# A change to a kernel

A Trainium2 kernel in Tile. Each change is traced through the code before it is run; then its result is given, and at the end why.

## The reference

~~~python
import numpy as np
import jax
import jax.numpy as jnp
def _softmax(x, axis=-1):
    return jax.nn.softmax(x, axis=axis)
def _gelu(x):
    return jax.nn.gelu(x, approximate=True)
def _silu(x):
    return jax.nn.silu(x)
def _sigmoid(x):
    return jax.nn.sigmoid(x)
def _layernorm(x, axis=-1, eps=1e-05):
    m = jnp.mean(x, axis=axis, keepdims=True)
    v = jnp.var(x, axis=axis, keepdims=True)
    return (x - m) / jnp.sqrt(v + eps)
def _scatter_add(tgt, idx, src, axis=0):
    return tgt.at[idx].add(src)
def _segment_sum(src, seg, n):
    return jax.ops.segment_sum(src, seg, n)
kernel_name = 'mk_adaln_d1_jaxref_r8_be4a76'
def setup_inputs(seed: int=0):
    np.random.seed(seed)
    _w = jnp.asarray
    def _L0_attn_setup():
        import jax, jax.numpy as jnp
        import numpy as np
        def _prefix_scan_causal(x, a):
            def combine(c1, c2):
                a1, x1 = c1
                a2, x2 = c2
                return (a2 * a1, a2 * x1 + x2)
            _, h = jax.lax.associative_scan(combine, (a, x), axis=1)
            return h
        key = jax.random.key(seed)
        ks = jax.random.split(key, 4)
        B, S, D = (8, 512, 128)
        scale = 1.0 / np.sqrt(D)
        x = jax.random.normal(ks[0], (B, S, D), dtype=jnp.float32)
        Wg = jax.random.normal(ks[1], (D, D), dtype=jnp.float32) * scale
        Wv = jax.random.normal(ks[2], (D, D), dtype=jnp.float32) * scale
        Wd = jax.random.normal(ks[3], (D, D), dtype=jnp.float32) * scale
        bg = jnp.zeros((D,), jnp.float32)
        bv = jnp.zeros((D,), jnp.float32)
        bd = jnp.full((D,), 1.0, jnp.float32)
        return {'x': x, 'Wg': Wg, 'bg': bg, 'Wv': Wv, 'bv': bv, 'Wd': Wd, 'bd': bd}
    _L0_attn_in = _L0_attn_setup()
    def _L0_ffn_setup():
        import jax, jax.numpy as jnp
        import numpy as np
        D, H, O, E, TOPK = (128, 512, 128, 8, 2)
        B, L = (2, 256)
        ROUTE_SCALE = 1.0
        key = jax.random.key(seed)
        ks = jax.random.split(key, 7)
        gb = float(np.sqrt(6.0 / (E + D)))
        return {'x': jax.random.normal(ks[0], (B, L, D), dtype=jnp.float32), 'gate_w': jax.random.uniform(ks[1], (E, D), jnp.float32, -gb, gb), 'gate_b': jnp.zeros((E,), jnp.float32), 'w1': jax.random.normal(ks[2], (E, D, H), jnp.float32) * 0.02, 'b1': jnp.zeros((E, H), jnp.float32), 'w2': jax.random.normal(ks[3], (E, H, O), jnp.float32) * 0.02, 'b2': jnp.zeros((E, O), jnp.float32)}
    _L0_ffn_in = _L0_ffn_setup()
    _L0_c = _w((lambda *s: np.random.randn(*s).astype(np.float32) * 0.05)(32, 128))
    _L0_wmod = _w((lambda *s: np.random.randn(*s).astype(np.float32) * 0.05)(128, 6 * 128) * 128 ** (-0.5))
    _d = {'L0_attn_x': _L0_attn_in['x'], 'L0_attn_Wg': _L0_attn_in['Wg'], 'L0_attn_bg': _L0_attn_in['bg'], 'L0_attn_Wv': _L0_attn_in['Wv'], 'L0_attn_bv': _L0_attn_in['bv'], 'L0_attn_Wd': _L0_attn_in['Wd'], 'L0_attn_bd': _L0_attn_in['bd'], 'L0_ffn_gate_w': _L0_ffn_in['gate_w'], 'L0_ffn_gate_b': _L0_ffn_in['gate_b'], 'L0_ffn_w1': _L0_ffn_in['w1'], 'L0_ffn_b1': _L0_ffn_in['b1'], 'L0_ffn_w2': _L0_ffn_in['w2'], 'L0_ffn_b2': _L0_ffn_in['b2'], 'L0_c': _L0_c, 'L0_wmod': _L0_wmod}
    _x0 = _d['L0_attn_x']
    _d['L0_attn_x'] = jax.random.normal(jax.random.fold_in(jax.random.key(seed), 1), (32, 256, 128), dtype=_x0.dtype)
    del _x0
    return _d
def reference(L0_attn_x, L0_attn_Wg, L0_attn_bg, L0_attn_Wv, L0_attn_bv, L0_attn_Wd, L0_attn_bd, L0_ffn_gate_w, L0_ffn_gate_b, L0_ffn_w1, L0_ffn_b1, L0_ffn_w2, L0_ffn_b2, L0_c, L0_wmod):
    def _L0_attn_ref(x, Wg, bg, Wv, bv, Wd, bd):
        import jax, jax.numpy as jnp
        import numpy as np
        def _prefix_scan_causal(x, a):
            def combine(c1, c2):
                a1, x1 = c1
                a2, x2 = c2
                return (a2 * a1, a2 * x1 + x2)
            _, h = jax.lax.associative_scan(combine, (a, x), axis=1)
            return h
        g = jax.nn.sigmoid(jnp.einsum('bsd,ed->bse', x, Wg) + bg)
        a = jax.nn.sigmoid(jnp.einsum('bsd,ed->bse', x, Wd) + bd)
        v = jnp.einsum('bsd,ed->bse', x, Wv) + bv
        h = _prefix_scan_causal((1.0 - a) * v, a)
        return h * g
    def _L0_ffn_ref(x, gate_w, gate_b, w1, b1, w2, b2):
        import jax, jax.numpy as jnp
        import numpy as np
        D, H, O, E, TOPK = (128, 512, 128, 8, 2)
        B, L = (2, 256)
        ROUTE_SCALE = 1.0
        Bb, Ll, Dd = x.shape
        N = Bb * Ll
        x_flat = x.reshape(N, Dd)
        logits = x_flat @ gate_w.T + gate_b
        probs = jax.nn.softmax(logits * ROUTE_SCALE, axis=-1)
        topk_vals, topk_idx = jax.lax.top_k(probs, TOPK)
        dense_gate = jnp.zeros((N, E), probs.dtype).at[jnp.arange(N)[:, None], topk_idx].set(topk_vals)
        h = jax.nn.relu(jnp.einsum('nd,edh->neh', x_flat, w1) + b1)
        y = jnp.einsum('neh,eho->neo', h, w2) + b2
        out_flat = jnp.einsum('ne,neo->no', dense_gate, y)
        return out_flat.reshape(Bb, Ll, O)
    x = L0_attn_x
    mod = (_silu(L0_c) @ L0_wmod).reshape(L0_c.shape[0], 6, 1, -1)
    sa, ca, ga, sb, cb, gb = (mod[:, 0], mod[:, 1], mod[:, 2], mod[:, 3], mod[:, 4], mod[:, 5])
    ga = (2 * (ga >= 0) - 1) * jnp.maximum(jnp.abs(ga), 0.25)
    gb = (2 * (gb >= 0) - 1) * jnp.maximum(jnp.abs(gb), 0.25)
    h = _layernorm(x, axis=-1) * (1 + ca) + sa
    x = x + ga * _L0_attn_ref(h, L0_attn_Wg, L0_attn_bg, L0_attn_Wv, L0_attn_bv, L0_attn_Wd, L0_attn_bd)
    h = _layernorm(x, axis=-1) * (1 + cb) + sb
    x = x + gb * _L0_ffn_ref(h, L0_ffn_gate_w, L0_ffn_gate_b, L0_ffn_w1, L0_ffn_b1, L0_ffn_w2, L0_ffn_b2)
    return x
_drawn_inputs = setup_inputs
def setup_inputs(seed=0):
    import zlib
    import numpy as np
    out = dict(_drawn_inputs(seed))
    spreads = {'L0_attn_bg': (0.0, 0.8),
     'L0_attn_bv': (0.0, 0.632),
     'L0_attn_bd': (1.0, 0.6),
     'L0_ffn_gate_b': (0.0, 0.8),
     'L0_ffn_b1': (0.0, 0.8),
     'L0_ffn_b2': (0.0, 0.612)}
    factors = {'L0_ffn_gate_w': 3.684, 'L0_ffn_w1': 6.886, 'L0_ffn_w2': 5.409}
    for name, (base, spread) in spreads.items():
        noise = np.random.default_rng([zlib.crc32(name.encode()), seed]).standard_normal(out[name].shape)
        drawn = base * np.exp(spread * noise) if base else spread * noise
        out[name] = jnp.asarray(drawn.astype(out[name].dtype))
    for name, factor in factors.items():
        out[name] = (out[name] * factor).astype(out[name].dtype)
    return out
~~~

## The kernel

This version passes the check below.

~~~python
from contextlib import ExitStack, nullcontext
import concourse.bass as bass
import concourse.tile as tile
from concourse import mybir
from concourse._compat import with_exitstack
from concourse.masks import make_identity
F32 = mybir.dt.float32
F32R = mybir.dt.float32r
BF16 = mybir.dt.bfloat16
I32 = mybir.dt.int32
U32 = mybir.dt.uint32
AF = mybir.ActivationFunctionType
ALU = mybir.AluOpType
AX = mybir.AxisListType
WAIT = mybir.DependencyInfo(mybir.DependencyClass.Sync, mybir.DependencyReason.DATA)
P = 128
T = 4
BLK = 256
TAKE = (2, 3, 4, 5, 6, 7, 8, 10, 12)
CUT = 9
HEAD = "n0|m0 n1|r0 m1 n2|R0 r1 m2 n3|R1 r2 m3 n4|R2 r3 m4 n5"
LATE = 3
XE = 3
EARLY = 3
PW = 3
AHEAD = (0, 200, 300, 400)
BACK = 2
SKIP = 8
HA = 53
YTB = 8
CLAG = 3
HALF = 15
LN1G = {**{s: 1 for s in range(12)}, 12: 2, 14: 2}
@with_exitstack
def adaln_moe(ctx: ExitStack, tc: tile.TileContext, x, Wg, bg, Wv, bv, Wd, bd,
              gate_w, gate_b, w1, b1, w2, b2, c, wmod, out):
    nc = tc.nc
    NB, S, D = x.shape
    E, _, H = w1.shape
    NH = H // P
    N = NB * S
    ST = T * P
    NS = N // ST
    BPS = ST // S
    JB = T // BPS
    K = 2
    CAP = N + BLK
    NJ = BLK // P
    RW = D + 2
    xf = x.rearrange("b s d -> (b s) d")
    of = out.rearrange("b s d -> (b s) d")
    cp = ctx.enter_context(tc.tile_pool(name="cp", bufs=1))
    dp = ctx.enter_context(tc.tile_pool(name="dp", bufs=1, space=bass.MemoryType.DRAM))
    wk = ctx.enter_context(tc.tile_pool(name="wk", bufs=2))
    bk = ctx.enter_context(tc.tile_pool(name="bk", bufs=3))
    psa = ctx.enter_context(tc.tile_pool(name="psa", bufs=1, space=bass.MemoryType.PSUM))
    psb = ctx.enter_context(tc.tile_pool(name="psb", bufs=1, space=bass.MemoryType.PSUM))
    ct = cp.tile([NB, D], F32, name="ct")
    nc.scalar.dma_start(ct, c)
    xa = cp.tile([P, NS, T, D], F32, name="xa")
    def load_x(s):
        nc.sync.dma_start(xa[:, s], xf[s * ST:(s + 1) * ST].rearrange("(t p) d -> p t d", p=P))
    load_x(0)
    wm = cp.tile([P, 6 * D], F32, name="wm")
    nc.sync.dma_start(wm, wmod)
    rows = cp.tile([P, D], F32, name="rows")
    nc.vector.memset(rows, 0.0)
    for i, b in enumerate((bg, bv, bd)):
        nc.scalar.dma_start(rows[i:i + 1, :], b.rearrange("(o d) -> o d", o=1))
    wls = cp.tile([P, 3, D], F32, name="wls")
    for i, w in enumerate((Wg, Wv, Wd)):
        nc.sync.dma_start(wls[:, i], w)
    nc.sync.dma_start(rows[3:3 + E * NH, :], b1.rearrange("e (k p) -> (e k) p", p=P))
    nc.sync.dma_start(rows[3 + E * NH:3 + E * NH + E, :], gate_w)
    gbb = cp.tile([P, E], F32, name="gbb")
    b2r = cp.tile([E, D], F32, name="b2r")
    for s in range(1, XE):
        load_x(s)
    ident = cp.tile([P, P], F32, name="ident")
    with tc.high_priority():
        make_identity(nc, ident)
    nc.gpsimd.dma_start(gbb, gate_b.partition_broadcast(P))
    nc.gpsimd.dma_start(b2r, b2)
    ones_f = cp.tile([P, P], F32, name="ones_f")
    nc.vector.memset(ones_f, 1.0)
    ones_b = cp.tile([P, P], BF16, name="ones_b")
    nc.vector.memset(ones_b, 1.0)
    tri = cp.tile([P, P], BF16, name="tri")
    nc.gpsimd.affine_select(tri, ones_b, pattern=[[1, P]], compare_op=ALU.is_gt, fill=0.0, base=0, channel_multiplier=-1)
    ones_r = cp.tile([2, P], F32R, name="ones_r")
    nc.vector.tensor_copy(ones_r, ones_f[0:2, :])
    def iota_f(name, n, step):
        ti = cp.tile([P, n], I32, name=name + "i")
        nc.gpsimd.iota(ti, pattern=[[step, n]], base=0, channel_multiplier=0)
        tf = cp.tile([P, n], F32, name=name)
        nc.vector.tensor_copy(tf, ti)
        return tf
    iota8 = iota_f("iota8", E, 1)
    capc = iota_f("capc", E, CAP)
    def full(s):
        return max(0, -((E * (BLK - 1) - K * (s + 1) * ST) // BLK))
    def touched(s):
        return (K * (s + 1) * ST + E * (BLK - 1)) // BLK
    CLS = [CUT] + list(range(TAKE[-1], NS))
    NC = len(CLS)
    CB = CAP // BLK
    iop_i = cp.tile([P, 1], I32, name="iop_i")
    nc.gpsimd.iota(iop_i, pattern=[[1, 1]], base=0, channel_multiplier=1)
    iop = cp.tile([P, 1], F32, name="iop")
    nc.vector.tensor_copy(iop, iop_i)
    ecb = cp.tile([P, NC, E], F32, name="ecb")
    estep = cp.tile([P, NC, E], F32, name="estep")
    nc.vector.memset(estep, 1.0)
    nc.vector.memset(estep[:, :, E - 1:], float(1 - E))
    nc.vector.memset(estep[:, NC - 1, E - 1:], 0.0)
    for q in range(NC):
        nc.vector.tensor_scalar(ecb[:, q], capc, 1.0 / BLK, None, op0=ALU.mult)
    dst = cp.tile([P, NS * T, K], I32, name="dst")
    nc.gpsimd.iota(dst, pattern=[[P, NS * T], [N, K]], base=0, channel_multiplier=1)
    RSQ = 8.0 / 3.0
    with tc.high_priority():
        th = cp.tile([NB, D], F32, name="th")
        nc.scalar.activation(th, ct, AF.Tanh, scale=0.5)
        sl = cp.tile([NB, D], F32, name="sl")
        nc.vector.scalar_tensor_tensor(sl, th, 1.0, ct, op0=ALU.add, op1=ALU.mult)
        pt = psa.tile([P, 512], F32, tag="pq", name="ptsl")
        nc.tensor.transpose(pt[:, :NB], sl, ident[:NB, :NB])
        sT = cp.tile([P, NB], F32, name="sT")
        nc.vector.tensor_scalar(sT, pt[:, :NB], 0.5, None, op0=ALU.mult)
        pm = psa.tile([P, 512], F32, tag="pq", name="pm")
        for j in range(5):
            nc.tensor.matmul(pm[:, j * NB:(j + 1) * NB], wm[:, j * D:(j + 1) * D], sT, start=True, stop=True)
        sa = cp.tile([P, NB], F32, name="sa")
        nc.vector.tensor_copy(sa, pm[:, 0:NB])
        ca = cp.tile([P, NB], F32, name="ca")
        nc.vector.tensor_scalar(ca, pm[:, NB:2 * NB], 1.0, 1.0 / RSQ, op0=ALU.add, op1=ALU.mult)
        sb = cp.tile([P, NB], F32, name="sb")
        nc.vector.tensor_copy(sb, pm[:, 3 * NB:4 * NB])
        cb = cp.tile([P, NB], F32, name="cb")
        nc.vector.tensor_scalar(cb, pm[:, 4 * NB:5 * NB], 1.0, 1.0 / RSQ, op0=ALU.add, op1=ALU.mult)
        def guarded(dst_ap, src, shape, scale, name):
            g = cp.tile(shape[:1] + [3] + shape[1:], F32, name=name)
            nc.vector.tensor_scalar(g[:, 0], src, 0.0, None, op0=ALU.max)
            nc.vector.tensor_scalar(g[:, 2], src, 0.0, -1.0, op0=ALU.min, op1=ALU.mult)
            nc.vector.scalar_tensor_tensor(g[:, 0], g[:, 0], 0.25, g[:, 2], op0=ALU.max, op1=ALU.max)
            nc.vector.tensor_scalar(g[:, 1], src, 0.0, 2.0 * scale, op0=ALU.is_ge, op1=ALU.mult)
            nc.vector.scalar_tensor_tensor(dst_ap, g[:, 1], -scale, g[:, 0], op0=ALU.add, op1=ALU.mult)
        gq = cp.tile([P, NB], F32, name="gq")
        guarded(gq, pm[:, 2 * NB:3 * NB], [P, NB], 0.25, "gm")
        ngq = cp.tile([P, NB], F32, name="ngq")
        nc.vector.tensor_scalar(ngq, gq, -1.0, None, op0=ALU.mult)
    with tc.high_priority():
        pt = psa.tile([P, 512], F32, tag="pt", name="ptw")
        for i in range(3):
            nc.tensor.transpose(pt[:, i * D:(i + 1) * D], wls[:, i], ident)
        wT = cp.tile([P, 3, D], F32, name="wT")
        nc.vector.tensor_copy(wT.rearrange("p a d -> p (a d)"), pt[:, :3 * D])
        pt = psa.tile([P, 512], F32, tag="pz", name="ptrows", bufs=2)
        nc.tensor.transpose(pt[:, :P], rows, ident)
        cols = cp.tile([P, P], F32, name="cols")
        nc.vector.tensor_copy(cols, pt[:, :P])
        hb = cp.tile([P, 3], F32, name="hb")
        nc.vector.tensor_scalar(hb, cols[:, 0:3], 0.5, None, op0=ALU.mult)
    bvc = cols[:, 1:2]
    gwT = cols[:, 3 + E * NH:3 + E * NH + E]
    O_B1 = 2 * H
    WW = 2 * H + NH
    wd = dp.tile([E, P, WW], F32, name="wd")
    wr = cp.tile([P, E, H], F32, name="wr")
    b2w = cp.tile([K, E, D], F32R, name="b2w")
    b2s = cp.tile([E, 2, D], F32R, name="b2s")
    N3 = 3 * NB
    mr3 = cp.tile([N3, D], BF16, name="mr3")
    sel = cp.tile([N3, NB], BF16, name="sel")
    def late_constants():
        nc.vector.tensor_copy(b2s[:, 0], b2r)
        nc.vector.tensor_tensor(b2s[:, 1], b2r, b2s[:, 0], op=ALU.subtract)
        for h in range(2):
            nc.sync.dma_start(b2w[h:h + 1].bitcast(F32), b2s[:, h].bitcast(F32))
        sT3 = cp.tile([P, 3, NB], F32, name="sT3")
        nc.vector.tensor_copy(sT3, sT.unsqueeze(1).to_broadcast([P, 3, NB]))
        pr = psa.tile([P, 512], F32, tag="pq", name="pr")
        nc.tensor.matmul(pr[:N3, :D], sT3.rearrange("p a b -> p (a b)"), wm[:, 5 * D:], start=True, stop=True)
        mr = cp.tile([N3, D], F32, name="mr")
        guarded(mr, pr[:N3, :D], [N3, D], 1.0, "gr")
        nc.vector.tensor_copy(mr3, mr)
        for i in (1, 2, 2):
            w = slice(i * NB, (i + 1) * NB)
            nc.vector.tensor_tensor(mr[w], mr[w], mr3[w], op=ALU.subtract)
            nc.vector.tensor_copy(mr3[w], mr[w])
        nc.vector.tensor_tensor(sel, ident[:N3, 0:NB], ident[:N3, NB:2 * NB], op=ALU.add)
        nc.vector.tensor_tensor(sel, sel, ident[:N3, 2 * NB:N3], op=ALU.add)
    def stage(e):
        w1s = bk.tile([P, H], F32, tag="hh", name=f"w1s{e}")
        nc.sync.dma_start(w1s, w1[e])
        wh = bk.tile([P, WW], F32, tag="ww", name=f"wh{e}", bufs=5)
        nc.scalar.activation(wh[:, :H].bitcast(F32R), w1s, AF.Copy)
        nc.gpsimd.tensor_tensor(wh[:, H:2 * H].bitcast(F32R), w1s, wh[:, :H], op=ALU.subtract)
        nc.gpsimd.tensor_copy(wh[:, O_B1:], cols[:, 3 + e * NH:3 + (e + 1) * NH])
        nc.sync.dma_start(wd[e], wh)
    reg = dp.tile([E * CAP + BLK, RW], F32, name="reg")
    yd = dp.tile([K * N, D], F32, name="yd")
    base = cp.tile([P, E], F32, name="base0")
    nc.vector.tensor_copy(base, capc)
    done = cp.tile([P, E], F32, name="done0")
    nc.vector.memset(done, 0.0)
    pad = cp.tile([P, NJ, RW], F32, name="pad")
    nc.vector.memset(pad, 0.0)
    padi = cp.tile([P, NJ], I32, name="padi")
    nc.gpsimd.iota(padi, pattern=[[P, NJ]], base=K * N, channel_multiplier=1)
    nc.vector.tensor_copy(pad[:, :, D + 1].bitcast(I32), padi)
    def into_reg(ins, group):
        for g in ("scat", "fill", "rows"):
            tc.declare_no_dep(ins, group=g, reason="rows of other pairs")
        tc.add_to_no_dep_group(group, ins)
    f = nc.sync.dma_start(reg[E * CAP:E * CAP + BLK].rearrange("(t p) d -> p t d", p=P), pad)
    tc.add_to_no_dep_group("fill", f.ins)
    mh = cp.tile([P, T, 1], F32, name="mh")
    nc.vector.memset(mh, -0.5)
    def stats(mv, src, name):
        n = src.shape[1]
        st = wk.tile([P, T, 6], F32, tag=f"st{name[0]}", name=f"st{name}")
        for j in range(n):
            nc.vector.bn_stats(st[:, j], src[:, j])
        for j in range(n):
            nc.vector.bn_aggr(mv[:, j], st[:, j])
    def rsqrt(mv, name, s):
        n = mv.shape[1]
        def t1(nm, dt=F32):
            return wk.tile([P, n, 1], dt, tag=f"{nm}{name[0]}{n}", name=f"{nm}{name}")
        v, y, r = t1("nv"), t1("ny"), t1("nr")
        if s < PW:
            nc.vector.tensor_scalar(v, mv[:, :, 1:2], 1e-5, RSQ ** -2, op0=ALU.add, op1=ALU.mult)
            nc.gpsimd.tensor_tensor(y, v, mh[:, :n], op=ALU.pow)
        else:
            t = t1("nt")
            nc.vector.tensor_scalar(v, mv[:, :, 1:2], 1e-5, None, op0=ALU.add)
            nc.vector.tensor_scalar(y.bitcast(I32), v.bitcast(I32), 1, None, op0=ALU.logical_shift_right)
            nc.vector.tensor_scalar(y.bitcast(I32), y.bitcast(I32), -1.0, float(0x5f3759df), op0=ALU.mult, op1=ALU.add)
            nc.vector.tensor_tensor(t, y, y, op=ALU.mult)
            nc.vector.tensor_tensor(t, t, v, op=ALU.mult)
            nc.vector.scalar_tensor_tensor(t, t, -10.0 / 3.0, t, op0=ALU.add, op1=ALU.mult)
            nc.vector.scalar_tensor_tensor(y, t, 5.0, y, op0=ALU.add, op1=ALU.mult)
            nc.vector.tensor_tensor(t, y, y, op=ALU.mult)
            nc.vector.scalar_tensor_tensor(t, t, -0.5 * RSQ ** -2, v, op0=ALU.mult, op1=ALU.mult)
            nc.vector.scalar_tensor_tensor(y, t, 1.5, y, op0=ALU.add, op1=ALU.mult)
        nc.vector.scalar_tensor_tensor(r, mv[:, :, 0:1], -1.0, y, op0=ALU.mult, op1=ALU.mult)
        return y, r
    ln1 = {}
    def a_norm(s):
        g = LN1G.get(s, 0)
        if g:
            mv = wk.tile([P, g * T, 2], F32, tag=f"mva{g}", name=f"mva{s}")
            for i in range(g):
                stats(mv[:, i * T:(i + 1) * T], xa[:, s + i], f"a{s + i}")
            y, r = rsqrt(mv, f"a{s}", s)
            for i in range(g):
                ln1[s + i] = (y[:, i * T:(i + 1) * T], r[:, i * T:(i + 1) * T])
        y, r = ln1[s]
        xn = wk.tile([P, T, D], F32, tag="xn", name=f"xn{s}")
        for j in range(T):
            last = nc.scalar.activation(xn[:, j], xa[:, s, j], AF.Identity, scale=y[:, j], bias=r[:, j])
        return dict(s=s, xn=xn, last=last)
    def early(s, tag, name, bufs=1):
        if s < EARLY:
            return psb.tile([P, ST], F32, tag=tag, name=name, bufs=bufs)
        return psa.tile([P, ST], F32, tag="pt", name=name)
    def a_mix(a):
        s, xn = a["s"], a["xn"]
        px = early(s, "p1", f"px{s}", 2)
        for j in range(T):
            nc.tensor.transpose(px[:, j * P:(j + 1) * P], xn[:, j], ident)
        h1 = wk.tile([P, ST], F32, tag="h1", name=f"h1{s}")
        for q in range(BPS):
            b = s * BPS + q
            nc.scalar.activation(h1[:, q * S:(q + 1) * S], px[:, q * S:(q + 1) * S], AF.Identity,
                                 scale=ca[:, b:b + 1], bias=sa[:, b:b + 1])
        pz = []
        for i in (2, 1, 0):
            z = psa.tile([P, ST], F32, tag="pz", name=f"pz{s}_{i}", bufs=2)
            nc.tensor.matmul(z, wT[:, i], h1, start=True, stop=True)
            pz.append(z)
            if i == 2:
                ta = wk.tile([P, ST], F32, tag="ta", name=f"ta{s}")
                nc.scalar.activation(ta, z, AF.Tanh, scale=0.5, bias=hb[:, 2:3])
                aa = wk.tile([P, ST], F32, tag="aa", name=f"aa{s}")
                nc.scalar.activation(aa, ta, AF.Copy, scale=0.5, bias=0.5)
                for q in range(BPS):
                    w = slice(q * S, (q + 1) * S)
                    b = s * BPS + q
                    nc.vector.tensor_scalar(ta[:, w], ta[:, w], ngq[:, b:b + 1], gq[:, b:b + 1], op0=ALU.mult, op1=ALU.add)
            elif i == 1:
                nc.vector.scalar_tensor_tensor(ta, z, bvc, ta, op0=ALU.add, op1=ALU.mult)
            else:
                tg = wk.tile([P, ST], F32, tag="tg", name=f"tg{s}")
                a["last"] = nc.scalar.activation(tg, z, AF.Tanh, scale=0.5, bias=hb[:, 0:1])
        hs = wk.tile([P, ST], F32, tag="hs", name=f"hs{s}")
        for q in range(BPS):
            z = slice(q * S, (q + 1) * S)
            nc.vector.tensor_tensor_scan(hs[:, z], aa[:, z], ta[:, z], 0.0, op0=ALU.mult, op1=ALU.add)
        nc.vector.scalar_tensor_tensor(hs, tg, 1.0, hs, op0=ALU.add, op1=ALU.mult)
        a["og"] = hs
    def a_res(a):
        s, og = a["s"], a["og"]
        xt = xa[:, s]
        po = early(s, "pbx", f"po{s}")
        for j in range(T):
            nc.tensor.transpose(po[:, j * P:(j + 1) * P], og[:, j * P:(j + 1) * P], ident)
        xm = xt.rearrange("p t d -> p (t d)")
        nc.vector.tensor_tensor(xm, po, xm, op=ALU.add)
        mv = wk.tile([P, T, 2], F32, tag="mvb", name=f"mvb{s}")
        stats(mv, xt, f"b{s}")
        y, r = rsqrt(mv, f"b{s}", s)
        xn = wk.tile([P, T, D], F32, tag="xm", name=f"xm{s}")
        for j in range(T):
            a["last"] = nc.scalar.activation(xn[:, j], xt[:, j], AF.Identity, scale=y[:, j], bias=r[:, j])
        a["xn"] = xn
    def a_route(a, base):
        s, xn = a["s"], a["xn"]
        ph = early(s, "pby", f"ph{s}")
        for j in range(T):
            nc.tensor.transpose(ph[:, j * P:(j + 1) * P], xn[:, j], ident)
        hT = wk.tile([P, ST], F32, tag="hT", name=f"hT{s}")
        for q in range(BPS):
            b = s * BPS + q
            nc.scalar.activation(hT[:, q * S:(q + 1) * S], ph[:, q * S:(q + 1) * S], AF.Identity,
                                 scale=cb[:, b:b + 1], bias=sb[:, b:b + 1])
        pl = psa.tile([P, 512], F32, tag="pq", name=f"pl{s}")
        for j in range(T):
            nc.tensor.matmul(pl[:, j * E:(j + 1) * E], hT[:, j * P:(j + 1) * P], gwT, start=True, stop=True)
        pb = psa.tile([P, ST], F32, tag="pt", name=f"pb{s}")
        for j in range(T):
            nc.tensor.transpose(pb[:, j * P:(j + 1) * P], hT[:, j * P:(j + 1) * P], ident)
        rw = wk.tile([P, T, K, RW], F32, tag="rw", name=f"rw{s}", bufs=3)
        a["last"] = nc.scalar.activation(rw[:, :, :, 0:D], pb.rearrange("p (t d) -> p t d", d=D).unsqueeze(2).to_broadcast([P, T, K, D]), AF.Copy)
        lg = wk.tile([P, T, E], F32, tag="lg", name=f"lg{s}")
        nc.vector.tensor_tensor(lg, pl[:, :T * E].rearrange("p (t e) -> p t e", e=E),
                                gbb.unsqueeze(1).to_broadcast([P, T, E]), op=ALU.add)
        m8 = wk.tile([P, T, E], F32, tag="m8", name=f"m8{s}")
        i8 = wk.tile([P, T, E], U32, tag="i8", name=f"i8{s}")
        for j in range(T):
            nc.vector.max(m8[:, j], lg[:, j])
        for j in range(T):
            nc.vector.max_index(i8[:, j], m8[:, j], lg[:, j])
        idf = wk.tile([P, T, K], F32, tag="idf", name=f"idf{s}")
        nc.vector.tensor_copy(idf, i8[:, :, 0:K])
        oh = wk.tile([P, T, K, E], F32, tag="oh", name=f"oh{s}")
        nc.vector.tensor_tensor(oh, iota8.unsqueeze(1).unsqueeze(1).to_broadcast([P, T, K, E]),
                                idf.unsqueeze(3).to_broadcast([P, T, K, E]), op=ALU.is_equal)
        mk = wk.tile([P, T + 1, E], BF16, tag="mk", name=f"mk{s}")
        nc.vector.memset(mk[:, T], 0.0)
        nc.vector.tensor_tensor(mk[:, :T], oh[:, :, 0], oh[:, :, 1], op=ALU.add)
        nq = (T + 1) * E
        pq = psa.tile([P, 512], F32, tag="pq", name=f"pq{s}")
        nc.tensor.matmul(pq[:, :nq], tri, mk.rearrange("p t e -> p (t e)"), start=True, stop=False)
        for j in range(T):
            nc.tensor.matmul(pq[:, (j + 1) * E:nq].rearrange("p (t e) -> p t e", e=E), ones_b,
                             mk[:, j].unsqueeze(1).to_broadcast([P, T - j, E]), start=False, stop=(j == T - 1))
        d8 = wk.tile([P, T, E], F32, tag="d8", name=f"d8{s}")
        nc.vector.tensor_tensor(d8, m8, m8[:, :, 0:1].to_broadcast([P, T, E]), op=ALU.subtract)
        e8 = wk.tile([P, T, E], F32, tag="e8", name=f"e8{s}")
        nc.scalar.activation(e8, d8, AF.Exp)
        rk = wk.tile([P, T + 1, E], F32, tag="rk", name=f"rk{s}", bufs=3)
        nc.vector.tensor_tensor(rk, pq[:, :nq].rearrange("p (t e) -> p t e", e=E),
                                base.unsqueeze(1).to_broadcast([P, T + 1, E]), op=ALU.add)
        nc.vector.tensor_tensor(oh, oh, rk[:, :T].unsqueeze(2).to_broadcast([P, T, K, E]), op=ALU.mult)
        pf = wk.tile([P, T, K], F32, tag="pf", name=f"pf{s}")
        nc.vector.tensor_reduce(pf, oh, axis=AX.X, op=ALU.add)
        pi = wk.tile([P, T * K], I32, tag="pi", name=f"pi{s}", bufs=3)
        nc.vector.tensor_copy(pi, pf.rearrange("p t k -> p (t k)"))
        sm = wk.tile([P, T], F32, tag="sm", name=f"sm{s}")
        nc.vector.tensor_reduce(sm, e8, axis=AX.X, op=ALU.add)
        rc = wk.tile([P, T], F32, tag="rc", name=f"rc{s}")
        nc.vector.reciprocal(rc, sm)
        nc.vector.tensor_tensor(rw[:, :, :, D], e8[:, :, 0:K], rc.unsqueeze(2).to_broadcast([P, T, K]), op=ALU.mult)
        nc.gpsimd.tensor_copy(rw[:, :, :, D + 1].bitcast(I32), dst[:, s * T:(s + 1) * T])
        def send(j, k):
            w = nc.gpsimd.indirect_dma_start(
                out=reg, out_offset=bass.IndirectOffsetOnAxis(ap=pi[:, j * K + k:j * K + k + 1], axis=0),
                in_=rw[:, j, k], in_offset=None, bounds_check=E * CAP - 1, oob_is_err=False)
            into_reg(w.ins, "scat")
            return w.ins
        sending.extend((s, send, j, k) for j in range(T) for k in range(K))
        return rk[:, T]
    sending = []
    sent = []
    held = []
    def drip(n, behind):
        for _ in range(min(n, len(sending))):
            s, send, j, k = sending.pop(0)
            w = send(j, k)
            tc.add_manual_dep(w, behind.ins.name, WAIT, reason="pace of the rows on their way out")
            sent.append(w)
            if not sending or sending[0][0] != s:
                while held and held[0][0] <= s:
                    blocks.extend(held.pop(0)[1])
    def table(i, counts, done, n, last):
        C = len(counts)
        V = C * E
        def t1(shape, name, dt=F32):
            return wk.tile([P] + shape, dt, tag=f"{name}{C}{last}", name=f"{name}{i}")
        ci = t1([C, E], "ci", I32)
        for q, b in enumerate(counts):
            up = BLK - 1 if last or q + 1 < C else 0
            nc.vector.scalar_tensor_tensor(ci[:, q], b, float(up), capc, op0=ALU.add, op1=ALU.subtract)
        nc.vector.tensor_scalar(ci, ci, BLK.bit_length() - 1, None, op0=ALU.logical_shift_right)
        nb = t1([C + 1, E], "nb")
        nc.vector.tensor_copy(nb[:, 0], done)
        nc.vector.tensor_copy(nb[:, 1:], ci)
        if C > 1:
            if not last:
                nc.vector.tensor_tensor(nb[:, 1], nb[:, 1], nb[:, 2], op=ALU.min)
            nc.vector.tensor_tensor(nb[:, 1], nb[:, 1], done, op=ALU.max)
        av = t1([V], "av")
        nc.vector.tensor_tensor(av.rearrange("p (c e) -> p c e", e=E), nb[:, 1:], nb[:, :C], op=ALU.subtract)
        cf = t1([V], "cf")
        nc.vector.tensor_tensor_scan(cf, ones_f[:, :V], av, 0.0, op0=ALU.mult, op1=ALU.add)
        g = t1([V], "g")
        nc.vector.tensor_tensor(g.rearrange("p (c e) -> p c e", e=E), nb[:, 1:], ecb[:, :C], op=ALU.add)
        nc.vector.tensor_tensor(g, g, cf, op=ALU.subtract)
        dg = t1([V], "dgt")
        nc.vector.memset(dg[:, V - 1:], float(E * CB))
        nc.vector.tensor_tensor(dg[:, :V - 1], g[:, 1:], g[:, :V - 1], op=ALU.subtract)
        sc = t1([2, V], "sc")
        sm = t1([2], "smt")
        es = estep[:, NC - C:].rearrange("p c e -> p (c e)")
        nc.vector.scalar_tensor_tensor(sc[:, 0], cf, iop, es, op0=ALU.is_le, op1=ALU.mult, accum_out=sm[:, 0:1])
        nc.vector.scalar_tensor_tensor(sc[:, 1], cf, iop, dg, op0=ALU.is_le, op1=ALU.mult, accum_out=sm[:, 1:2])
        tb = wk.tile([P, 2], I32, tag="tb", name=f"tb{i}", bufs=4)
        nc.vector.tensor_copy(tb[:, 0:1], sm[:, 0:1])
        nc.vector.tensor_scalar(sm[:, 1:2], sm[:, 1:2], iop, done[:, 0:1], op0=ALU.add, op1=ALU.add)
        nc.vector.tensor_scalar(tb[:, 1:2], sm[:, 1:2], float(E * CB), float(BLK), op0=ALU.min, op1=ALU.mult)
        if last:
            return tb, None
        nd = wk.tile([P, E], F32, tag="done", name=f"done{i}")
        nc.vector.tensor_tensor(g, av, cf, op=ALU.subtract)
        nc.vector.tensor_scalar(g, g, float(n), 0.0, op0=ALU.add, op1=ALU.max)
        nc.vector.tensor_tensor(g, g, av, op=ALU.min)
        nc.vector.tensor_tensor(nd, g[:, :E], done, op=ALU.add)
        for q in range(1, C):
            nc.vector.tensor_tensor(nd, nd, g[:, q * E:(q + 1) * E], op=ALU.add)
        return tb, nd
    def fills(base):
        fi = wk.tile([1, E], I32, tag="fi", name="fi")
        nc.vector.tensor_copy(fi, base[0:1, :])
        for e in range(E):
            r = nc.sync.value_load(fi[0:1, e:e + 1], min_val=e * CAP, max_val=e * CAP + N)
            w = nc.sync.dma_start(reg[bass.ds(r, BLK)].rearrange("(t p) d -> p t d", p=P), pad)
            into_reg(w.ins, "fill")
    loaded = []
    def b_load(n, tb, i):
        with tc.issue_after(loaded[-1].ins) if loaded else nullcontext():
            e = nc.sync.value_load(tb[i:i + 1, 0:1], min_val=0, max_val=E - 1)
            r = nc.sync.value_load(tb[i:i + 1, 1:2], min_val=0, max_val=E * CAP)
        xr = bk.tile([P, NJ, RW], F32, tag="xr", name=f"xr{n}", bufs=YTB + 6)
        w = nc.sync.dma_start(xr, reg[bass.ds(r, BLK)].rearrange("(t p) d -> p t d", p=P))
        tc.add_to_no_dep_group("rows", w.ins)
        for x in sent[-2 * K * T:]:
            tc.add_manual_dep(w.ins, x.name, WAIT, reason="its rows")
        ww = bk.tile([P, WW], F32, tag="ww", name=f"ww{n}", bufs=5)
        b = dict(n=n, xr=xr, ww=ww, tb=tb, i=i)
        loaded.append(nc.sync.dma_start(ww, wd[bass.ds(e, 1)].rearrange("o p f -> p (o f)")))
        return b
    def b_in(b):
        n, xr = b["n"], b["xr"]
        px = psb.tile([P, 512], F32, tag="pbx", name=f"pbx{n}")[:, :BLK]
        for j in range(NJ):
            nc.tensor.transpose(px[:, j * P:(j + 1) * P], xr[:, j, 0:D], ident)
        xs = bk.tile([P, 2, BLK], F32R, tag="xs", name=f"xs{n}")
        nc.scalar.activation(xs[:, 0], px, AF.Copy)
        nc.vector.tensor_tensor(xs[:, 1], px, xs[:, 0], op=ALU.subtract)
        b["xs"] = xs
    def b_up(b):
        n, xs, ww = b["n"], b["xs"], b["ww"]
        hh = bk.tile([P, NH, BLK], F32, tag="hh", name=f"hh{n}")
        for k0 in range(0, NH, 2):
            p1 = psb.tile([P, 2, BLK], F32, tag="p1", name=f"p1{n}_{k0}", bufs=2)
            for k in (k0, k0 + 1):
                z = p1[:, k - k0]
                hi = ww[:, k * P:(k + 1) * P].bitcast(F32R)
                lo = ww[:, H + k * P:H + (k + 1) * P].bitcast(F32R)
                nc.tensor.matmul(z, hi, xs[:, 0], start=True, stop=False)
                nc.tensor.matmul(z, hi, xs[:, 1], start=False, stop=False)
                nc.tensor.matmul(z, lo, xs[:, 0], start=False, stop=True)
            for k in (k0, k0 + 1):
                bias = ww[:, O_B1 + k:O_B1 + k + 1]
                if k % 4 == 1 and n < HA:
                    nc.vector.tensor_scalar(hh[:, k], p1[:, k - k0], bias, 0.0, op0=ALU.add, op1=ALU.max)
                else:
                    w = nc.scalar.activation(hh[:, k], p1[:, k - k0], AF.Relu, bias=bias)
                    b.setdefault("last", w)
        b["hh"] = hh
    def b_down(b):
        n, xr, hh, i = b["n"], b["xr"], b["hh"], b["i"]
        py = psb.tile([P, 512], F32, tag="pby", name=f"pby{n}")[:, :NJ * D]
        e = nc.tensor.value_load(b["tb"][i:i + 1, 0:1], min_val=0, max_val=E - 1)
        we = wr[:, bass.ds(e, 1), :].rearrange("p o f -> p (o f)")
        b2t = b2w[:, bass.ds(e, 1), :].to_broadcast([2, NJ, D])
        nc.tensor.matmul(py.rearrange("p (j d) -> p j d", d=D), ones_r, b2t, start=True, stop=False)
        for j in range(NJ):
            for k in range(NH):
                nc.tensor.matmul(py[:, j * D:(j + 1) * D], hh[:, k, j * P:(j + 1) * P], we[:, k * D:(k + 1) * D],
                                 start=False, stop=(j == NJ - 1 and k == NH - 1))
        yt = bk.tile([P, NJ, D], F32, tag="yt", name=f"yt{n}", bufs=YTB)
        for j in range(NJ):
            nc.scalar.activation(yt[:, j], py[:, j * D:(j + 1) * D], AF.Copy, scale=xr[:, j, D:D + 1])
        for j in range(NJ):
            w = nc.gpsimd.indirect_dma_start(
                out=yd, out_offset=bass.IndirectOffsetOnAxis(ap=xr[:, j, D + 1:D + 2].bitcast(I32), axis=0),
                in_=yt[:, j], in_offset=None, bounds_check=K * N - 1, oob_is_err=False)
            for g in ("yscat", "yrows"):
                tc.declare_no_dep(w.ins, group=g, reason="rows of other pairs")
            tc.add_to_no_dep_group("yscat", w.ins)
    def c_load(s):
        yk = wk.tile([P, K, T, D], F32, tag="yk", name=f"yk{s}")
        step = JB if s >= HALF else T
        for j0 in range(0, T, step):
            for k in range(K):
                r = k * N + s * ST + j0 * P
                w = nc.sync.dma_start(yk[:, k, j0:j0 + step], yd[r:r + step * P].rearrange("(t p) d -> p t d", p=P))
                tc.add_to_no_dep_group("yrows", w.ins)
        return s, yk, step
    def c_add(s, yk, step):
        gt = psa.tile([P, 512], F32, tag="pq", name=f"gt{s}")[:, :BPS * D].rearrange("p (q d) -> p q d", d=D)
        for q in range(BPS):
            b = s * BPS + q
            nc.tensor.matmul(gt[:, q], sel[:, b:b + 1].to_broadcast([N3, P]), mr3, start=True, stop=True)
        ot = wk.tile([P, T, D], F32, tag="ot", name=f"ot{s}")
        for j0 in range(0, T, step):
            js = slice(j0, j0 + step)
            nc.vector.tensor_tensor(ot[:, js], yk[:, 0, js], yk[:, 1, js], op=ALU.add)
            for q in range(j0 // JB, (j0 + step) // JB):
                jq = slice(q * JB, (q + 1) * JB)
                nc.vector.tensor_tensor(ot[:, jq], ot[:, jq], gt[:, q].unsqueeze(1).to_broadcast([P, JB, D]), op=ALU.mult)
            nc.vector.tensor_tensor(ot[:, js], ot[:, js], xa[:, s, js], op=ALU.add)
            nc.sync.dma_start(of[s * ST + j0 * P:s * ST + (j0 + step) * P].rearrange("(t p) d -> p t d", p=P), ot[:, js])
    blocks = []
    flow = []
    ended = []
    adding = []
    nload = 0
    LOOK = 4
    def b_step():
        nonlocal nload
        i = len(flow)
        while nload < len(blocks) and nload < i + 1 + LOOK:
            tb, q, ends = blocks[nload]
            blocks[nload] = b_load(nload, tb, q)
            blocks[nload]["ends"] = ends
            nload += 1
        b = blocks[i] if i < len(blocks) else None
        flow.append(b)
        if b:
            b_in(b)
        if i >= 1 and flow[i - 1]:
            b_up(flow[i - 1])
            drip(1 if alive else 2, flow[i - 1]["last"])
        if i >= 2 and flow[i - 2]:
            b_down(flow[i - 2])
            ended.extend(flow[i - 2]["ends"])
        if len(adding) >= CLAG or (adding and not ended and i >= len(blocks)):
            c_add(*adding.pop(0))
        if ended:
            adding.append(c_load(ended.pop(0)))
    slot = 0
    alive = True
    def between():
        nonlocal slot
        slot += 1
        if slot % SKIP and len(blocks) - len(flow) > BACK:
            b_step()
    counts = []
    st = {}
    def late():
        for s in range(XE, NS):
            load_x(s)
        for e in range(E):
            nc.sync.dma_start(wr[:, e].rearrange("p (k o) -> p k o", o=D), w2[e].rearrange("(k p) o -> p k o", p=P))
    steps = [[("nmrR".index(w[0]), int(w[1:])) for w in part.split()] for part in HEAD.split("|")]
    done_ = {x for part in steps for x in part}
    for t in range(NS + 3):
        fs = [(i, t - i) for i in range(4)]
        fs = [(f, s) for f, s in fs if 0 <= s < NS and (f, s) not in done_]
        if fs:
            steps.append(fs)
    for t, todo in enumerate(steps):
        def step3(s):
            nonlocal base, done
            with tc.high_priority(AHEAD[3] * (s >= EARLY)):
                base = a_route(st[s], base)
                if s in CLS:
                    b = cp.tile([P, E], F32, name=f"cnt{s}")
                    nc.vector.tensor_copy(b, base)
                    base = b
                    counts.append(b)
                nb = len(blocks) + sum(len(x) for _, x in held)
                if s in TAKE:
                    n = full(s) - nb
                    tb, done = table(s, counts[:1] * (s > CUT) + [base], done, n, False)
                    held.append((s, [(tb, q, []) for q in range(n)]))
                elif s == NS - 1:
                    n = touched(s) - nb
                    tb, done = table(NS, counts, done, n, True)
                    fills(base)
                    rest = [(tb, q, []) for q in range(n)]
                    held.append((s, rest))
                    z = 0
                    for c in CLS:
                        u = max(E, touched(c) - nb) if c == CUT else touched(c) - nb
                        rest[u - 1][2].extend(range(z, c + 1))
                        z = c + 1
        def step2(s):
            with tc.high_priority(AHEAD[2] * (s >= EARLY)):
                a_res(st[s])
        def step1(s):
            with tc.high_priority(AHEAD[1] * (s >= EARLY)):
                a_mix(st[s])
        def step0(s):
            with tc.high_priority(AHEAD[0] * (s >= EARLY)):
                st[s] = a_norm(s)
        for i, s in todo:
            (step0, step1, step2, step3)[i](s)
            drip(2 if t < len(steps) - NS or len(sending) > K * T else 1, st[s]["last"])
            between()
        if t == 0:
            for e in range(E):
                stage(e)
            late()
        if t == LATE:
            late_constants()
    alive = False
    while len(flow) < len(blocks) + 2 or ended or adding:
        b_step()
    assert not sending and not held
_INS = ['L0_attn_x', 'L0_attn_Wg', 'L0_attn_bg', 'L0_attn_Wv', 'L0_attn_bv', 'L0_attn_Wd', 'L0_attn_bd',
        'L0_ffn_gate_w', 'L0_ffn_gate_b', 'L0_ffn_w1', 'L0_ffn_b1', 'L0_ffn_w2', 'L0_ffn_b2', 'L0_c', 'L0_wmod']
_OUTS = [((32, 256, 128), 'float32')]
def kernel(**inputs):
    import numpy as _np
    import concourse.bacc as _bacc
    import concourse.tile as _tile
    from concourse import mybir as _mybir
    from concourse.bass_utils import run_bass_kernel_spmd as _run
    nc = _bacc.Bacc("TRN2", target_bir_lowering=False, num_devices=1)
    arrays, args = {}, []
    for name in _INS:
        a = _np.ascontiguousarray(inputs[name])
        arrays[f"in_{name}_dram"] = a
        args.append(nc.dram_tensor(f"in_{name}_dram", a.shape, _mybir.dt.from_np(a.dtype), kind="ExternalInput").ap())
    for i, (shape, dtype) in enumerate(_OUTS):
        dt = _mybir.dt.from_np(_np.dtype(dtype))
        args.append(nc.dram_tensor(f"out_{i}_dram", shape, dt, kind="ExternalOutput").ap())
    with _tile.TileContext(nc, schedule_with_timeline_sim=True) as tc:
        adaln_moe(tc, *args)
    r = _run(nc, [arrays], core_ids=[0])
    got = tuple(r.results[0][f"out_{i}_dram"] for i in range(len(_OUTS)))
    return got[0]
~~~

## The check

Each version is built for the chip and then run in the instruction-level simulator with its race detector on. The run must end, and the outputs must be finite and agree with the reference within bounds. A version can fail by a data race, a semaphore race, a deadlock, NaN or inf, wrong values, a read of memory that it has not written, or a refusal by the build. The simulator fills memory that was never written with NaN and refuses most reads of bytes that still belong to an earlier tile. Tile gives a tile its slot at its first write; tiles of one tag take their slots in the order in which the code first writes them, while other ready work may be reordered; a deadlock over slots is found when the kernel is built.

## Change 1, to the kernel above

~~~diff
--- before.py
+++ after.py
@@ -16,7 +16,7 @@
 P = 128
 T = 4
 BLK = 256
-TAKE = (2, 3, 4, 5, 6, 7, 8, 10, 12)
+TAKE = tuple(range(2, 13))
 CUT = 9
 HEAD = "n0|m0 n1|r0 m1 n2|R0 r1 m2 n3|R1 r2 m3 n4|R2 r3 m4 n5"
 LATE = 3
@@ -24,8 +24,7 @@
 EARLY = 3
 PW = 3
 AHEAD = (0, 200, 300, 400)
-BACK = 2
-SKIP = 8
+BACK = 5
 HA = 53
 YTB = 8
 CLAG = 3
@@ -541,7 +540,7 @@
     nload = 0
     LOOK = 4
     def b_step():
-        nonlocal nload
+        nonlocal nload, behind
         i = len(flow)
         while nload < len(blocks) and nload < i + 1 + LOOK:
             tb, q, ends = blocks[nload]
@@ -554,7 +553,9 @@
             b_in(b)
         if i >= 1 and flow[i - 1]:
             b_up(flow[i - 1])
-            drip(1 if alive else 2, flow[i - 1]["last"])
+            behind = flow[i - 1]["last"]
+        if behind:
+            drip(1 if alive else 2, behind)
         if i >= 2 and flow[i - 2]:
             b_down(flow[i - 2])
             ended.extend(flow[i - 2]["ends"])
@@ -562,13 +563,8 @@
             c_add(*adding.pop(0))
         if ended:
             adding.append(c_load(ended.pop(0)))
-    slot = 0
     alive = True
-    def between():
-        nonlocal slot
-        slot += 1
-        if slot % SKIP and len(blocks) - len(flow) > BACK:
-            b_step()
+    behind = None
     counts = []
     st = {}
     def late():
@@ -620,8 +616,10 @@
                 st[s] = a_norm(s)
         for i, s in todo:
             (step0, step1, step2, step3)[i](s)
-            drip(2 if t < len(steps) - NS or len(sending) > K * T else 1, st[s]["last"])
-            between()
+            n = min(len(blocks) - len(flow) - BACK * (len(todo) == 4), 2 if len(todo) == 3 else 1)
+            drip(3 if len(todo) < 4 and t > EARLY else 1 if n > 0 else 2, st[s]["last"])
+            for _ in range(n):
+                b_step()
         if t == 0:
             for e in range(E):
                 stage(e)
@@ -629,7 +627,7 @@
         if t == LATE:
             late_constants()
     alive = False
-    while len(flow) < len(blocks) + 2 or ended or adding:
+    while len(flow) < len(blocks) + 2 or ended or adding or sending:
         b_step()
     assert not sending and not held
 _INS = ['L0_attn_x', 'L0_attn_Wg', 'L0_attn_bg', 'L0_attn_Wv', 'L0_attn_bv', 'L0_attn_Wd', 'L0_attn_bd',
~~~

### Trace

1. The diff, hunk by hunk.
 - `TAKE = tuple(range(2, 13))`: a table is now also made at s=9 and s=11. Touches tags `tb` (4 slots), `done` and `ci1`/`ci2`-style scratch, plus `done` and `blocks`.
 - `BACK = 5`, `SKIP` removed: pacing constants.
 - `b_step`: `nonlocal behind`; `behind` is kept from the latest `b_up`, and the drip now also runs when `flow[i-1]` is None.
 - `slot` and `between()` removed; `behind = None` added.
 - The main loop has new drip counts and zero to two `b_step()` calls per stage.
 - The tail loop continues while `sending` is not empty.
 - No tile, shape, engine operand or DMA form changes. No pool grows, so no space sum is needed.

2. Python names. `behind` is bound in `adaln_moe`, so `nonlocal` is legal, and `behind = None` runs before the first `b_step()`. `drip(n, behind)` has its own parameter. `step3` assigns its own local `n`, so the loop's `n` is separate. `SKIP` has no remaining use.

3. Block counts. full(s) = ceil((1024(s+1) − 2040)/256): s=2 gives 5, s=3 gives 9, s=4 gives 13, then 4 more each, so s=9 gives 33, s=11 gives 41 and s=12 gives 45. Every new table has n=4.

4. Does the table at s=9 use the right classes? 9 is in `CLS`, so `counts` has one entry, but `counts[:1] * (s > CUT)` is empty at s=9, and the list is `[base]` with C=1. `base` is the copy `cnt9`, written just above. At s=10, 11 and 12 C=2, with `counts[:1]` being cnt9. Available blocks are the sum of floor(count) less `done`, and full(s) bounds that sum from below, so n=4 always exist. `nb[:, 1]` is held at or above `done`, so no difference goes negative.

5. Do the end marks still hold? At s=15 nb=45, as before. For c=9, touched is 47, so u = max(8, 2) = 8. Tables through s=9 take only class-0 blocks. Later ones take class 0 first. Either class 0 is not exhausted, leaving at most 47−45=2, or at most one partial block per expert is left, at most 8. Later marks are 14, 18, 22 and 26, with `rest` of length 71−45=26. Closed.

6. Pacing by hand. Nineteen parts: t=3..5 are R,r,m,n from `HEAD`; t=6..15 are n,m,r,R; t=16,17,18 hold 3, 2 and 1 stages.
 - t=3, t=4: 8 sends queued at R, drip 2 four times, 0 left.
 - t=5: R2 queues 8 and holds 5 blocks; after n5 `blocks`=5, flow=0.
 - t=6: n=5−0−5=0. R3 queues 8, 6 left.
 - t=7: 4, 2, 0; `blocks`=9. R4 queues 8, n=1, drip leaves 7, `b_step` i=0 loads blocks 0..4; `behind` is None.
 - t=8: three steps, flow=4, 1 left. R5 gives 9, n=0, drip 2 leaves 7, `blocks`=13.
 - t=9: n, m, r step: flow=7, 1 left. R6 gives 9; one drip finishes s=5, `blocks`=17; step, flow=8.
 - t=10: flow 11 before R7, 12 after, `blocks`=21. The pattern repeats with 4 blocks and 8 sends per part.

7. Question: can table s deadlock on the 4 `tb` slots, since `b_down` reads `b["tb"]` late? Table 6 is the fifth and needs table 2's slot, with blocks 0..4. `b_down(4)` is in `b_step` i=6, and flow is 7 at R6, so it is already written. Table 7 is made at flow 11 and needs block 8, whose `b_down` is at i=10. In general table s is made at flow 4s−17 and needs block 4s−20, downed at i=4s−18. The margin is exact but met through s=12. The last table needs an even older one. Those readers never depend on the waiting table, so no cycle forms.

8. `rw` and `pi` have 3 slots. At each route at most one send of s−1 is left (four at R14→R15, see step 9), so tile s−3 has all its sends written. Closed.

9. Tail. Flow is 32 after t=15, `blocks`=41, 7 sends left. t=16: m15 takes 3+1+1, flow 34; r14 sends the last 2, `blocks`=45, flow 36; R13 leaves 3, flow 38. t=17: r15 drains, flow 39; R14 leaves 4, flow 40. t=18: R15 makes 12, drip 3 and one step leave 8, flow 41. Tail steps i=41..44 drip 2 each, reaching 0 at i=44; the held 26 arrive and `blocks`=71. At i=45, loads 45..49 start before `b_in(45)`. The assertion holds.

10. Question: `b_load` waits only for `sent[-16:]`; is any row read before its send lands? In steady state loads come at every step with about 2 sends between, so each send lies in some load's window on the in-order sync queue. At the tail, load 44 (i=40) sees 119 sends; load 45 sees 128 and covers 112..127. No gap.

11. The first load is the tight one: sent=33, so its window is 17..32 and sends 0..16 are not named. Send 32 reads `rw4`, which reuses `rw1`'s slot, so sends 8..15 finished; `rw3` reused `rw0`, covering 0..7. Send 16, the first of s=2, remains. No `yd` scatter has been issued yet, so the 16 named sends directly follow it on the gpsimd DMA processors, of which Tile has 8. If these are taken in turn, send 16 shares one with sends 24 and 32, and the Trainium skill's DMA page says the full increment count means that all the data landed. The rotation itself is not printed, so a little doubt remains.

12. Can a drip's wait cycle? A send waits on an activation already written: `st[s]["last"]` or an earlier `b_up`. That `b_up` depends on loads whose windows hold only older sends. Load i+4 waits for `ww` of block i−1, released by `b_up(i−1)`, which needs load i−1, earlier on sync. `LOOK` and the five `ww` slots are unchanged, and two `b_step` calls in a row repeat the same order. Acyclic.

13. `xr` has 14 slots against 7 blocks from load to `b_down`, plus scatters in flight; `yt` has 8 for one per step. `c_load` still follows the marked `b_down` through `ended`, after all sends. `fills` writes rows past the final counts, while loads up to 44 read full blocks below them; later loads come after it.

14. Weighing: the diff re-paces and adds two tables whose arithmetic holds. The closest accesses are the `tb` slot reuse, closed by `b_down(4s−20)` being written at flow 4s−17, and send 16 before the first load, closed by `sent[-2 * K * T:]` together with the shared completion counts. The forecast is a pass, with a race on `reg` as the leftover risk.

Verdict before the run: it passes the check (chance of passing: 83 in 100).

### Result

The version passed the check. It also gave the right result on a Trainium2 chip.

## Why change 1 passed

A near version produced NaN or inf:

~~~text
NonfiniteError: yd_182 has 1024 nan elements, 1.5625%
~~~

From that version to this one:

~~~diff
--- before.py
+++ after.py
@@ -17,5 +17,5 @@
 T = 4
 BLK = 256
-TAKE = (2, 3, 4, 5, 6, 7, 8, 10, 12)
+TAKE = tuple(range(2, 13))
 CUT = 9
 HEAD = "n0|m0 n1|r0 m1 n2|R0 r1 m2 n3|R1 r2 m3 n4|R2 r3 m4 n5"
@@ -25,5 +25,5 @@
 PW = 3
 AHEAD = (0, 200, 300, 400)
-BACK = 2
+BACK = 5
 HA = 53
 YTB = 8
@@ -541,5 +541,5 @@
     LOOK = 4
     def b_step():
-        nonlocal nload
+        nonlocal nload, behind
         i = len(flow)
         while nload < len(blocks) and nload < i + 1 + LOOK:
@@ -554,5 +554,7 @@
         if i >= 1 and flow[i - 1]:
             b_up(flow[i - 1])
-            drip(1 if alive else 2, flow[i - 1]["last"])
+            behind = flow[i - 1]["last"]
+        if behind:
+            drip(1 if alive else 2, behind)
         if i >= 2 and flow[i - 2]:
             b_down(flow[i - 2])
@@ -563,4 +565,5 @@
             adding.append(c_load(ended.pop(0)))
     alive = True
+    behind = None
     counts = []
     st = {}
@@ -614,7 +617,7 @@
         for i, s in todo:
             (step0, step1, step2, step3)[i](s)
-            block = len(blocks) - len(flow) > BACK
-            drip((1 if block else 2) + (len(sending) > K * T + T), st[s]["last"])
-            if block:
+            n = min(len(blocks) - len(flow) - BACK * (len(todo) == 4), 2 if len(todo) == 3 else 1)
+            drip(3 if len(todo) < 4 and t > EARLY else 1 if n > 0 else 2, st[s]["last"])
+            for _ in range(n):
                 b_step()
         if t == 0:
@@ -625,5 +628,5 @@
             late_constants()
     alive = False
-    while len(flow) < len(blocks) + 2 or ended or adding:
+    while len(flow) < len(blocks) + 2 or ended or adding or sending:
         b_step()
     assert not sending and not held
~~~

The tight place is the tail of `b_step`. If `i` reaches `len(blocks)` while sends are pending, it runs `flow.append(b)` with None. When `held` then releases blocks, that index is loaded but never gets `b_in`, `b_up` or `b_down`. This rule comes from the code.

In this version `drip(3 if len(todo) < 4 ...` leaves 8 sends at flow 41. Steps i=41 to 44 drip 2 each, `blocks` becomes 71, and i=45 finds a block. The margin is zero.

Recounting the near version: R15 leaves 16 sends at flow 38 with `blocks`=45. Steps 38 to 44 send 14, so 2 remain at i=45. That entry becomes None, its drip releases the 26 last blocks, and block 45 is skipped. The assertion still passes, because sending is empty.

The message fits: 1024 of 65536 elements are 8 rows of the 512 that one `c_load` read takes, most likely pairs in block 45 whose `yd` rows were never written. The message does not name the block.

Recounted, the older kernel also leaves 16 sends after R15, but at flow 36, since `slot % SKIP` withheld some steps; steps 36 to 43 send them all, and `blocks` is 71 before i=45.

The trace in hindsight. The forecast was right. Step 9 decided it: its counts, 8 left at flow 41, 0 at i=44 and 71 blocks before i=45, recount correctly and keep block 45 in the flow. It used them for "The assertion holds", however, and never asked what a None entry does to a block released later; step 14 ranked `tb` reuse and send 16 as closest instead. Step 11 rests on a guess about how DMA processors are taken in turn; the pass shows no race reported for send 16 in the simulator, but does not establish that rotation or settle the ordering on a chip.

To carry over. When a change re-paces a software pipeline whose work list grows late, count whether the step index can reach the list's end before the pending release, since a None entry here skips that block for good.
